# A change to a kernel

A Trainium2 kernel in raw Bass. Each change is traced through the code before it is run; then its result is given, and at the end why.

## The inputs

From the reference program:

~~~python
kernel_name = 'mk_gnn_ffn_d2_gnn_r32_3b1503'
~~~

The reference program's inputs, by name, type and shape:

~~~text
x: float32 [3125, 256]
src: int32 [53125]
dst: int32 [53125]
L0_gnn_W1: float32 [256, 256]
L0_gnn_a1_src: float32 [4, 64]
L0_gnn_a1_dst: float32 [4, 64]
L0_gnn_W2: float32 [256, 256]
L0_gnn_a2_src: float32 [1, 256]
L0_gnn_a2_dst: float32 [1, 256]
L0_ffn_gate_w: float32 [256, 16]
L0_ffn_gate_b: float32 [16]
L0_ffn_w1: float32 [16, 256, 512]
L0_ffn_b1: float32 [16, 512]
L0_ffn_w2: float32 [16, 512, 256]
L0_ffn_b2: float32 [16, 256]
L0_ffn_gamma: float32 [256]
L0_ffn_beta: float32 [256]
L1_gnn_W_qkv: float32 [256, 768]
L1_gnn_b_qkv: float32 [768]
L1_gnn_W_out: float32 [256, 256]
L1_gnn_b_out: float32 [256]
L1_ffn_Wr: float32 [256, 8]
L1_ffn_br: float32 [8]
L1_ffn_ln_g: float32 [8, 256]
L1_ffn_ln_b: float32 [8, 256]
L1_ffn_W1: float32 [8, 256, 1024]
L1_ffn_b1: float32 [8, 1024]
L1_ffn_W2: float32 [8, 1024, 256]
L1_ffn_b2: float32 [8, 256]
~~~

## The kernel

This version passes the check below. Parts that the changes do not touch are left out, as marked.

~~~python
from contextlib import ExitStack, contextmanager
import numpy as np
import concourse.bass as bass
from concourse import mybir
F32 = mybir.dt.float32
I32 = mybir.dt.int32
ALU = mybir.AluOpType
ACT = mybir.ActivationFunctionType
AX = mybir.AxisListType.X
N, D, E = 3125, 256, 53125
W = 125
NW = N // W
NV = NW + 1
NT = E // W
S = 2
TE = S * W
NT2 = (NT + S - 1) // S
GG = 5
G = GG * S
NB = 48
NGRP = NB * GG
NS = NGRP * S
PC = 2
PQ = NGRP // PC
# ... lines 25 to 27 left out
EPS = 1e-5
KC = D // 128
# ... lines 30 to 38 left out
ATT = [dict(H=4, ROW=260), dict(H=1, ROW=257), dict(H=8, ROW=512)]
def build(nc, t):
    with ExitStack() as top:
        def sb(name, shape, dt=F32, stack=top):
            return stack.enter_context(nc.sbuf_tensor(name, shape, dt))
        sems = [[]]
        def sem(name):
            sems[-1].append(nc.alloc_semaphore(name=name))
            return sems[-1][-1]
        def gather_sem(name):
            return top.enter_context(nc.semaphore(name))
        @contextmanager
        def phase():
            sems.append([])
            with ExitStack() as ph:
                yield ph
            mine = sems.pop()
            if mine:
                with nc.Block() as clear:
                    @clear.gpsimd
                    def _(pool):
                        for s in mine:
                            pool.sem_clear(s)
            for s in mine:
                nc.release_semaphore(s)
        v, a, g = nc.vector, nc.scalar, nc.gpsimd
        gate_tab = nc.dram_tensor("gate_tab", (NGRP, TE + 1), F32).ap()
        code_tab = nc.dram_tensor("code_tab", (NS, W), F32).ap()
        srcs_tab = nc.dram_tensor("srcs_tab", (NB, 128, G), I32).ap()
        row_tab = [nc.dram_tensor(f"row_tab{l}", (NV * W, ATT[l]["ROW"]), F32).ap() for l in range(3)]
        head_tab = [nc.dram_tensor(f"head_tab{l}", (NGRP, D + 2 * ATT[l]["H"]), F32).ap() for l in range(3)]
        xn_tab = [nc.dram_tensor(f"xn_tab{f}", (N, D), F32).ap() for f in range(2)]
        y_tab = [nc.dram_tensor(f"y_tab{f}", (2 * N + 128 * FFN[f]["NBLK"], D), F32).ap() for f in range(2)]
        xcur = sb("xcur", [W, NV, D])
        z = sb("z", [W, NV, D])
        ident = sb("ident", [128, 128])
        ones = sb("ones", [128, 128])
# ... lines 76 to 78 left out
        mcode = sb("mcode", [W, S, NGRP])
        first = sb("first", [W, S, NGRP])
        wtab = sb("wtab", [1, NGRP], I32)
# ... lines 82 to 84 left out
        stats = sb("stats", [W, NV, 6])
        mean = sb("mean", [W, NV])
        rstd = sb("rstd", [W, NV])
        lt = [sb(f"lt{k}", [W, NV]) for k in range(3)]
        dwin = sb("dwin", [W, NV, 4])
        def vd(_):
            v.drain()
        def mm(*args, **kw):
            return nc.tensor.matmul(*args, **kw)
        def slot(k, r, more, K):
            return (k + more) % K, r + (k + more) // K
        def over(engine, lo, hi, K, step):
            turns = (hi - lo) // K
            with engine.Fori(0, turns) as i:
                for k in range(K):
# ... lines 100 to 105 stand in the diff
            ends_i = sb("ends_i", [1, 2, NT], I32, ph)
            ends = sb("ends", [1, 2, NT2], F32, ph)
            low = sb("low", [1, 2, NT2], F32, ph)
            span = sb("span", [1, NT2], F32, ph)
            zrow = sb("zrow", [1, NT2], F32, ph)
            stair = sb("stair", [1, 2, NT2], F32, ph)
            tnum = sb("tnum", [1, NT2], F32, ph)
# ... lines 113 to 131 left out
            dco = sb("dco", [PQ, PC, S, W], F32, ph)
            mco = sb("mco", [PQ, PC, S, W], F32, ph)
            u = sb("u", [PQ, PC, S, W], F32, ph)
            hv = sb("hv", [PQ, PC], F32, ph)
# ... lines 136 to 145 stand in the diff
            s_bc = sem("a_bc")
            s_tb = sem("a_tb")
            s_er = gather_sem("a_er")
            s_rows = sem("a_rows")
            s_tr = sem("a_tr")
            s_trd = sem("a_trd")
            s_cols = sem("a_cols")
            s_out = sem("a_out")
            s_hf = sem("a_hf")
            block = ph.enter_context(nc.Block())
            @block.sync
# ... lines 157 to 170 stand in the diff
                pool.wait_ge(s_const, 1)
                g.affine_select(out=ident[:], in_=ones[:], compare_op=ALU.is_equal, fill=0.0, base=0,
                                pattern=[[-1, 128]], channel_multiplier=1).then_inc(s_const, 1)
                g.iota(iota_row[:], pattern=[[1, 128]], base=0, channel_multiplier=0,
                       allow_small_or_imprecise_dtypes=True).then_inc(s_const, 1)
                g.iota(iota_col[:], pattern=[[1, 1]], base=0, channel_multiplier=1,
                       allow_small_or_imprecise_dtypes=True).then_inc(s_const, 1)
                g.iota(tnum[:], pattern=[[1, NT2]], base=0, channel_multiplier=0,
                       allow_small_or_imprecise_dtypes=True).then_inc(s_const, 1)
                g.iota(bnum[:], pattern=[[PQ, PC]], base=0, channel_multiplier=1,
                       allow_small_or_imprecise_dtypes=True).then_inc(s_const, 1)
                pool.wait_ge(s_tb, 1)
                for c in range(PC):
                    for k in range(S):
                        g.indirect_dma_start(out=er_i[:, c, k, :], out_offset=None, in_=t["edges"],
# ... lines 186 to 198 stand in the diff
                        at = k * NGRP + c * PQ
                        for out, src in ((p_t[0], mco[:, c, k, :]), (p_t[1], st[:, c, k, :]),
                                         (p_t[2], er[:, c, k, W + 2:2 * W + 2])):
                            nc.tensor.transpose(out[:, at:at + PQ], src, ident[0:PQ, 0:PQ])
                    nc.tensor.transpose(p_w[:, c * PQ:(c + 1) * PQ], wb[:, c:c + 1], ident[0:PQ, 0:PQ])
# ... lines 204 to 220 stand in the diff
                v.tensor_copy(ends[0:1, 1, 0:NT2 - 1], ends_i[0:1, 1, 1:NT:S])
                vd(v.tensor_copy(ends[0:1, 1, NT2 - 1:NT2], ends_i[0:1, 1, NT - 1:NT]))
                vd(v.tensor_scalar(low[:], ends[:], -(W // 2) * 1.0, 1.0 / W, ALU.add, ALU.mult))
                vd(v.tensor_scalar(ends[:], low[:], MAGIC, None, ALU.add))
                vd(v.tensor_scalar(low[:], ends[:], MAGIC, None, ALU.subtract))
                vd(v.tensor_tensor(span[:], low[0:1, 1, :], low[0:1, 0, :], ALU.subtract))
                vd(v.tensor_tensor_scan(out=stair[0:1, 0, :], data0=span[:], data1=zrow[:], initial=0.0,
# ... lines 228 to 231 left out
                v.drain().then_inc(s_stair, 1)
                dve.wait_ge(s_bc, 1)
# ... lines 234 to 244 left out
                v.tensor_scalar(gone_far[:], row1[:], NT - 1.0, 8192.0, ALU.is_gt, ALU.mult)
                v.drain().then_inc(s_tb, 1)
                vd(v.tensor_tensor(wb[:], wlow[:], bnum[:], ALU.add))
# ... lines 248 to 253 stand in the diff
                dst = er[:, :, :, 1:W + 1]
                vd(v.tensor_tensor(st[:], dst, er[:, :, :, 0:W], ALU.not_equal))
                vd(v.tensor_tensor(st[:, :, 1, 0], st[:, :, 1, 0], gone[:], ALU.max))
                vd(v.tensor_scalar(gate[:, :, 0:TE].rearrange("p c (s w) -> p c s w", s=S), st[:], FAR, None, ALU.mult))
                v.memset(st[:, :, 0, 0:1], 1.0)
                vd(v.tensor_tensor(hd[:], dst, er[:, :, 0:1, 0:1].to_broadcast([PQ, PC, S, W]), ALU.is_equal))
                vd(v.tensor_tensor(dl[:], dst, w125[:].unsqueeze(2).unsqueeze(3).to_broadcast([PQ, PC, S, W]),
                                   ALU.subtract))
# ... lines 262 to 277 left out
                v.drain().then_inc(s_rows, 1)
                v.memset(hrow[:], -2.0)
                vd(v.memset(hr2[:], 1.0))
                dve.wait_ge(s_tr, 1)
                v.tensor_copy(mcode[:].rearrange("p s g -> p (s g)"), p_t[0][:, 0:NS])
# ... lines 283 to 329 stand in the diff
                    rows=None, row_dram=None, frees=None, fetch=None, normed=None):
            nb = (cols + 511) // 512
            with phase() as ph:
                KP = 4
                win = sb(name + "win", [W, KP, D], F32, ph)
                tr = sb(name + "tr", [128, KP, KC, 128], F32, ph)
                p_tr = [ph.enter_context(nc.psum_tensor(f"{name}p_tr{k}", [128, 512], F32)) for k in range(2)]
                p_o = [ph.enter_context(nc.psum_tensor(f"{name}p_o{k}", [128, 512 * nb], F32)) for k in range(2)]
                s_load, s_wts, s_var, s_std = sem(name + "load"), sem(name + "wts"), sem(name + "var"), sem(name + "std")
                s_normed = sem(name + "normed")
                s_slot = sem(name + "slot")
                s_turn = sem(name + "turn")
                s_feat = sem(name + "feat")
                s_prod = sem(name + "prod")
                s_emit = sem(name + "emit")
                s_row = sem2(name + "row")
                block = ph.enter_context(nc.Block())
                @block.sync
                def _(sp):
                    for dst, dram in loads:
                        sp.dma_start(dst, dram, allow_slow_non_contiguous=True).then_inc(s_load, 16)
# ... lines 351 to 355 left out
                    if rows is not None:
                        for k in range(2):
                            sp.sem_inc(s_row[k], 16)
                        with sp.Fori(0, NV // 2) as i:
                            for k in range(2):
                                sp.wait_ge(s_emit, i * 2 + k + 3)
                                sp.dma_start(row_dram[bass.ds(i * (2 * W) + k * W, W), :],
                                             rows[k][:]).then_inc(s_row[k], 16)
                        for k in range(2):
                            sp.wait_ge(s_row[k], 16 * (NV // 2 + 1))
                    sp.wait_ge(s_load, 16 * len(loads))
                @block.scalar
                def _(act):
                    act.sem_inc(s_feat, 2)
                    if norm:
                        norm_sqrt(act, s_var, s_std)
                    def features(j, k, r):
                        act.wait_ge(s_turn, j + 3)
                        act.wait_ge(s_prod, j + 1)
                        a.activation(tr[:, k, :, 0:W],
                                     p_tr[k % 2][:, 0:256].rearrange("p (c w) -> p c w", c=KC)[:, :, 0:W],
                                     ACT.Copy).then_inc(s_feat, 1)
                    over(act, 0, NV, KP, features)
                @block.vector
                def _(dve):
                    dve.sem_inc(s_emit, 2)
# ... lines 382 to 387 left out
                    def fill(j, k):
                        if k == 3 or not isinstance(j, int):
                            dve.wait_ge(s_turn, j - 1)
# ... lines 391 to 406 left out
                def _(pe):
# ... lines 408 to 413 left out
                    def turn(j, k):
                        pe.wait_ge(s_slot, j + 1)
                        pe.wait_ge(s_feat, j + 1)
                        for c in range(KC):
                            last = nc.tensor.transpose(p_tr[k % 2][:, c * 128:c * 128 + W],
                                                       win[:, k, c * 128:(c + 1) * 128], ident[0:W, 0:W])
                        last.then_inc(s_turn, 1)
                    def product(j, k):
                        pe.wait_ge(s_feat, j + 3)
                        pe.wait_ge(s_emit, j + 1)
                        for b in range(nb):
                            c0, c1 = b * 512, min(cols, b * 512 + 512)
                            for c in range(KC):
                                last = mm(p_o[k % 2][0:W, c0:c1], tr[:, k, c, 0:W], wt[:, c, c0:c1],
                                          start=c == 0, stop=c == KC - 1)
                        last.then_inc(s_prod, 1)
# ... lines 430 to 437 left out
        def edges(l, acc, scale):
# ... lines 439 to 441 left out
            GH = GG * H
            K = 3
            KZ = 1 if dots else 3
            PARTS = ((0, 3), (3, GG)) if dots else ((0, GG),)
# ... lines 446 to 451 left out
            with phase() as ph:
# ... lines 453 to 463 left out
                p_q = [ph.enter_context(nc.psum_tensor(f"{name}p_q{k}", [W, 512], F32)) for k in range(NG)]
# ... lines 465 to 500 left out
                def _(sp):
                    def load(n, k, r):
                        sp.wait_ge(s_q, n * NG + NG)
                        sp.dma_start(codet[k][:],
                                     code_tab[bass.ds(n * G, G), :].rearrange("(o g) e -> o (g e)", o=1)
                                     .to_broadcast([W, G * W])).then_inc(s_codes[k], 16)
                        sp.wait_ge(s_mx, n + 1)
                        sp.dma_start(idx[k][:], srcs_tab[bass.ds(n, 1)].rearrange("a p g -> (a p) g")
                                     ).then_inc(s_ld[k], 16)
                        sp.dma_start(gates[k][:],
                                     gate_tab[bass.ds(n * GG, GG), :].unsqueeze(1)
                                     .to_broadcast([GG, H, TE + 1])).then_inc(s_ld[k], 16)
                    over(sp, 0, NB, K, load)
                @block.gpsimd
                def _(pool):
                    def gather(n, k, r):
                        pool.wait_ge(s_ld[k], r * 32 + 32)
                        for q in range(G):
                            pool.wait_ge(s_z, n * G + (q + 1))
                            pool.sem_inc(s_go, 1)
                            g.indirect_dma_start(
                                out=rowbuf[k][:, q, 0:ATT[l]["ROW"]], out_offset=None, in_=row_tab[l],
                                in_offset=bass.IndirectOffsetOnAxis(ap=idx[k][:, q:q + 1], axis=0)
                            ).then_inc(s_rows[k], 16)
                    over(pool, 0, NB, K, gather)
# ... lines 526 to 772 left out
        def merge(l, acc, scale, finish):
            H, RW = ATT[l]["H"], D + 2 * ATT[l]["H"]
            name = f"m{l}_"
            with phase() as ph:
# ... lines 777 to 786 left out
                p_r = ph.enter_context(nc.psum_tensor(name + "p_r", [8, 512], F32))
                p_c = ph.enter_context(nc.psum_tensor(name + "p_c", [PQ, 512], F32))
# ... lines 789 to 797 left out
                def _(sp):
                    sp.dma_start(hrows[:], head_tab[l].rearrange("(c p) r -> p c r", p=PQ)).then_inc(s_in, 16)
                    sp.wait_ge(s_in, 16)
                @block.gpsimd
                def _(pool):
                    g.iota(winof[:], pattern=[[W, NV]], base=0, channel_multiplier=0,
                           allow_small_or_imprecise_dtypes=True).then_inc(s_iota, 1)
                @block.tensor
                def _(pe):
                    pe.sem_inc(s_p, 2)
                    pe.wait_ge(s_in, 16)
                    for c in range(PC):
                        last = nc.tensor.transpose(p_r[0:H, c * PQ:(c + 1) * PQ], hrows[:, c, D + H:RW],
# ... lines 811 to 813 left out
                    for c in range(PC):
                        last = nc.tensor.transpose(p_c[:, c * H:(c + 1) * H], hm[0:H, c * PQ:(c + 1) * PQ],
# ... lines 816 to 818 left out
                    with pe.Fori(0, NV // 2) as i:
                        for k in range(2):
                            pe.wait_ge(s_oh, i * 2 + k + 1)
                            pe.wait_ge(s_ev, i * 2 + k + 1)
                            for c in range(PC):
                                last = mm(p_w[k][:, 0:RW], oh[:, k, c, :], hrows[:, c, :],
# ... lines 825 to 827 left out
                def _(act):
                    act.sem_inc(s_ev, 2)
                    act.wait_ge(s_hx, 1)
                    a.activation(hr[:], hx[:], ACT.Exp, scale=scale).then_inc(s_hr, 1)
                    with act.Fori(0, NV // 2) as i:
                        for k in range(2):
                            act.wait_ge(s_p, i * 2 + k + 3)
                            a.activation(acc2[:, bass.ds(i * 2 + k, 1), :].rearrange("p a b -> p (a b)"),
                                         p_w[k][:, 0:RW], ACT.Copy).then_inc(s_ev, 1)
                    act.wait_ge(s_sh, 1)
                    a.activation(sm[0][:], sm[0][:], ACT.Exp, scale=scale)
                    a.activation(sm[1][:], sm[1][:], ACT.Exp, scale=scale).then_inc(s_ex, 1)
                @block.vector
                def _(dve):
# ... lines 842 to 849 left out
                    dve.wait_ge(s_in, 16)
                    top_m = p_c[:, 0:PC * H].rearrange("p (c h) -> p c h", h=H)
                    v.tensor_tensor(hx[:], hrows[:, :, D + H:RW], top_m, ALU.subtract).then_inc(s_hx, 1)
# ... lines 853 to 860 left out
                    with dve.Fori(0, NV // 2) as i:
                        for k in range(2):
                            dve.wait_ge(s_p, i * 2 + k + 1)
                            for c in range(PC):
                                last = v.tensor_scalar(oh[:, k, c, :], iota_row[0:PQ, 0:W],
                                                       winof[:, bass.ds(i * 2 + k, 1)], hdst[:, c:c + 1],
                                                       ALU.add, ALU.is_equal)
                            last.then_inc(s_oh, 1)
                    dve.wait_ge(s_ev, NV + 2)
# ... lines 870 to 879 left out
                    v.drain().then_inc(s_sh, 1)
# ... lines 881 to 891 left out
                    for c in range(0, NW, 5):
                        for k, ac in enumerate((acc1, ac2)):
                            v.tensor_tensor(part[k][:].rearrange("p w (h d) -> p w h d", h=H),
                                            ac[:, c:c + 5, 0:D].rearrange("p w (h d) -> p w h d", h=H),
                                            sm[k][:, c:c + 5, :].unsqueeze(3).to_broadcast([W, 5, H, D // H]),
                                            ALU.mult)
# ... lines 898 to 906 stand in the diff
            name = f"x{f}_"
            with ExitStack() as keep:
                logit = sb(name + "logit", [W, NV, NE], F32, keep)
                wt2 = [sb(f"{name}wt{k}", [W, NW], F32, keep) for k in range(2)]
                bexp = sb(name + "bexp", [1, NBLK], I32, keep)
                tok = sb(name + "tok", [128, NBLK], I32, keep)
                home = sb(name + "home", [128, NBLK], I32, keep)
                resident = keep.enter_context(ExitStack())
# ... lines 915 to 933 left out
                with phase() as ph:
# ... lines 935 to 956 left out
                    p_slot = ph.enter_context(nc.psum_tensor(name + "p_slot", [128, 512], F32))
                    s_const, s_both, s_ranks, s_dd, s_ee, s_var, s_std, s_again, s_hot, s_slot = [
                        sem(name + n) for n in ("const", "both", "ranks", "dd", "ee", "var", "std", "again",
                                                "hot", "slot")]
                    block = ph.enter_context(nc.Block())
                    @block.gpsimd
                    def _(pool):
                        g.iota(order[:], pattern=[[-1, NE]], base=NE, channel_multiplier=0,
                               allow_small_or_imprecise_dtypes=True).then_inc(s_const, 1)
                        g.iota(steps[:], pattern=[[128, NW]], base=0, channel_multiplier=0,
                               allow_small_or_imprecise_dtypes=True).then_inc(s_const, 1)
                        g.iota(bnum[:], pattern=[[1, NBLK]], base=0, channel_multiplier=0,
                               allow_small_or_imprecise_dtypes=True).then_inc(s_const, 1)
                        g.affine_select(out=lower[:], in_=ones[0:W, 0:W], compare_op=ALU.is_ge, fill=0.0, base=-1,
                                        pattern=[[1, W]], channel_multiplier=-1).then_inc(s_const, 1)
# ... lines 972 to 976 left out
                    def _(sp):
                        if f == 1:
                            sp.wait_ge(s_again, NW)
                            keep_rows(sp)
                        sp.wait_ge(s_xn, 32)
                    @block.tensor
                    def _(pe):
                        pe.wait_ge(s_both, 1)
                        flat = both[:].rearrange("p w e -> p (w e)")
                        mm(p_rank[:, 0:NW * NE], lower[:], flat, start=True, stop=True)
                        mm(p_col[:, 0:NW * NE], ones[0:W, 0:W], flat, start=True, stop=True).then_inc(s_ranks, 1)
                        for q in range(2 * NW):
                            if q % 10 == 0:
                                pe.wait_ge(s_hot, q // 10 + 1)
                            last = mm(p_slot[:, 0:NBLK], lanes[:, q, :], blks[:, q, :],
                                      start=q == 0, stop=q == 2 * NW - 1)
                        last.then_inc(s_slot, 1)
                    @block.scalar
                    def _(act):
                        if f == 1:
                            norm_sqrt(act, s_var, s_std)
                        act.wait_ge(s_dd, 1)
                        a.activation(ee[:], dd[:], ACT.Exp).then_inc(s_ee, 1)
# ... lines 1000 to 1084 left out
                with phase() as ph:
# ... lines 1086 to 1091 left out
                    p_x = [ph.enter_context(nc.psum_tensor(f"{name}p_x{k}", [128, 512], F32)) for k in range(2)]
                    p_h = [ph.enter_context(nc.psum_tensor(f"{name}p_h{k}", [128, max(4, FC), 128], F32)) for k in range(2)]
                    p_y = [ph.enter_context(nc.psum_tensor(f"{name}p_y{k}", [128, 512], F32)) for k in range(2)]
# ... lines 1095 to 1110 left out
                        def load(b, k):
                            ex = sp.value_load(bexp[0:1, bass.ds(b, 1)], min_val=0, max_val=NE - 1)
                            sp.dma_start(pack[k][:], t[f"pack{f}"][bass.ds(ex, 1)].rearrange("a p c -> (a p) c")
                                         ).then_inc(s_w[k], 16)
# ... lines 1115 to 1149 left out
                        def turn(b, k, r):
                            pe.wait_ge(s_xb[k], r * 16 + 16)
                            pe.wait_ge(s_xs, b + 1)
                            for c in range(KC):
                                last = nc.tensor.transpose(p_x[k % 2][:, c * 128:(c + 1) * 128],
                                                           xb[k][:, c * 128:(c + 1) * 128], ident[:])
                            last.then_inc(s_xt, 1)
# ... lines 1157 to 1193 left out
                    def _(act):
                        act.sem_inc(s_hs, 2 * FC)
                        def activate(b, k, r):
                            act.wait_ge(s_w[k], r * 16 + 16)
                            act.wait_ge(s_y, b + 1)
                            for j in range(FC):
                                if j % 4 == 0:
                                    act.wait_ge(s_h, b * FC + (j + 4 + 2 * FC))
                                a.activation(ht[k % 2][:, j, :], p_h[k % 2][:, j, :],
                                             ACT.Relu if f == 0 else ACT.Gelu,
                                             bias=pack[k][:, cf["ob"] + j:cf["ob"] + j + 1]).then_inc(s_hs, 1)
                        over(act, 0, NBLK, KS, activate)
                    @block.vector
                    def _(dve):
                        dve.sem_inc(s_xs, 2)
                        dve.sem_inc(s_ys, 2)
                        def features(b, k, r):
# ... lines 1211 to 1214 left out
                            else:
                                dve.wait_ge(s_w[k], r * 16 + 16)
                                for c in range(KC):
                                    last = v.tensor_scalar(xt[k % 2][:, c, :], p_x[k % 2][:, c * 128:(c + 1) * 128],
# ... lines 1219 to 1248 left out
                with phase() as ph:
                    CH = 5
# ... lines 1251 to 1253 left out
                    s_used, s_g, s_var, s_std, s_out, s_c, s_cen = [
                        sem(name + n) for n in ("used", "gam", "var2", "std2", "out", "c", "cen")]
                    block = ph.enter_context(nc.Block())
                    @block.scalar
                    def _(act):
                        if f == 0:
                            norm_sqrt(act, s_var, s_std)
# ... lines 1261 to 1293 left out
                    def _(sp):
# ... lines 1295 to 1297 left out
                        for c in range(0, NW, CH):
                            for k in range(2):
                                rows = y_tab[f][k * N + c * W:k * N + (c + CH) * W, :].rearrange(
# ... lines 1301 to 1305 left out
                        else:
                            outs = t["out"].rearrange("(w p) d -> p w d", p=W)
                            for w in range(0, NW, 5):
                                sp.wait_ge(s_used, w + 5)
                                split_rows(sp, lambda lo, hi: outs[lo:hi, w:w + 5, :],
                                           lambda lo, hi: xcur[lo:hi, w:w + 5, :], s_out)
                            sp.wait_ge(s_out, 32 * (NW // 5))
                        for c in range(NW // CH):
                            sp.wait_ge(s_got[c], 64)
        with ExitStack() as gat:
# ... lines 1316 to 1363 stand in the diff
                    def finish(c, part, l=l):
                        if l == 0:
                            vd(v.tensor_tensor(part[0][:], part[0][:], part[1][:], ALU.add))
                            v.tensor_scalar(z[:, c:c + 5, :], part[0][:], 0.0, None, ALU.max)
                        else:
                            vd(v.tensor_tensor(part[0][:], part[0][:], part[1][:], ALU.add))
                            v.tensor_tensor(xcur[:, c:c + 5, :], xcur[:, c:c + 5, :], part[0][:], ALU.add)
# ... lines 1371 to 1373 left out
        with phase() as ph:
            wq = sb("wq", [128, KC, 3 * D], F32, ph)
            bq = sb("bq", [W, 3 * D], F32, ph)
            rows = [sb(f"kv{k}", [W, 2 * D], F32, ph) for k in range(2)]
            def emit(j, k, p):
                v.tensor_tensor(z[:, bass.ds(j, 1), :].rearrange("p a b -> p (a b)"), p[0:W, 0:D], bq[:, 0:D], ALU.add)
                return v.tensor_tensor(rows[k][:], p[0:W, D:3 * D], bq[:, D:3 * D], ALU.add)
            project("pq_", z, 3 * D,
                    [(wq[:], t["Wqkv"].rearrange("(c p) o -> p c o", p=128)),
                     (bq[:], t["bqkv"].to_broadcast([W, 3 * D]))], wq, emit,
                    norm=True, rows=rows, row_dram=row_tab[2])
        with phase() as ph:
            RW = D + 2 * ATT[2]["H"]
# ... lines 1387 to 1397 left out
        with phase() as ph:
            wo = sb("wo", [128, KC, D], F32, ph)
            bo = sb("bo", [W, D], F32, ph)
            def add_bias(dve, s_load, s_wts, _):
                dve.wait_ge(s_load, 32)
                v.tensor_tensor(xcur[:], xcur[:], bo[:].unsqueeze(1).to_broadcast([W, NV, D]), ALU.add)
                v.drain().then_inc(s_wts, 1)
            def emit(j, k, p):
                xw = xcur[:, bass.ds(j, 1), :].rearrange("p a b -> p (a b)")
                return v.tensor_tensor(xw, xw, p[0:W, 0:D], ALU.add)
# ... lines 1408 to 1410 left out
def kernel(**inputs):
# ... lines 1412 to 1414 left out
    src, dst = x["src"], x["dst"]
# ... lines 1416 to 1453 left out
~~~

## The check

Each version is built for the chip and then run in the instruction-level simulator with its race detector on. The run must end, and the outputs must be finite and agree with the reference within bounds. A version can fail by a data race, a semaphore race, a deadlock, NaN or inf, wrong values, a read of memory that it has not written, or a refusal by the build. The simulator fills memory that was never written with NaN and refuses most reads of bytes that still belong to an earlier tile.

## Change 1, to the kernel above

~~~diff
--- before.py
+++ after.py
@@ -100,6 +100,115 @@
                     step(i * K + (lo + k), *slot(lo % K, i + lo // K, k, K))
             for n in range(lo + turns * K, hi):
                 step(n, n % K, n // K)
+        def norm_stats(dve, src, s_var, s_std):
+            with dve.Fori(0, 2) as i:
+                for w in range(NV // 2):
+                    window_stats(src, i * (NV // 2) + w)
+            norm_moments(dve, s_var, s_std)
+        def window_stats(src, w):
+            v.bn_stats(stats[:, bass.ds(w, 1), :].rearrange("p a b -> p (a b)"),
+                       src[:, bass.ds(w, 1), :].rearrange("p a b -> p (a b)"))
+        def norm_moments(dve, s_var, s_std, lo=0, hi=NV, turn=1):
+            at = slice(lo, hi)
+            v.drain()
+            v.tensor_tensor(mean[:, at], stats[:, at, 1], stats[:, at, 4], ALU.add)
+            v.tensor_tensor(lt[0][:, at], stats[:, at, 1], stats[:, at, 4], ALU.subtract)
+            vd(v.tensor_tensor(lt[1][:, at], stats[:, at, 2], stats[:, at, 5], ALU.add))
+            v.tensor_scalar(mean[:, at], mean[:, at], 0.5, None, ALU.mult)
+            vd(v.tensor_scalar(lt[2][:, at], lt[0][:, at], 0.25, None, ALU.mult))
+            vd(v.tensor_tensor(lt[0][:, at], lt[0][:, at], lt[2][:, at], ALU.mult))
+            vd(v.tensor_scalar(lt[1][:, at], lt[1][:, at], 1.0 / D, EPS, ALU.mult, ALU.add))
+            v.tensor_tensor(lt[0][:, at], lt[0][:, at], lt[1][:, at], ALU.add)
+            v.drain().then_inc(s_var, 1)
+            dve.wait_ge(s_std, turn)
+            vd(v.reciprocal(rstd[:, at], lt[2][:, at]))
+        def norm_apply(dve, src, dst):
+            with dve.Fori(0, 2) as i:
+                for k in range(NV // 2):
+                    w = i * (NV // 2) + k
+                    v.tensor_scalar(dst[:, bass.ds(w, 1), :].rearrange("p a b -> p (a b)"),
+                                    src[:, bass.ds(w, 1), :].rearrange("p a b -> p (a b)"),
+                                    mean[:, bass.ds(w, 1)], rstd[:, bass.ds(w, 1)],
+                                    ALU.subtract, ALU.mult)
+            v.drain()
+        def norm_sqrt(act, s_var, s_std, lo=0, hi=NV, turn=1):
+            act.wait_ge(s_var, turn)
+            a.activation(lt[2][:, lo:hi], lt[0][:, lo:hi], ACT.Sqrt).then_inc(s_std, 1)
+        def split_rows(sp, out_of, in_of, signal):
+            for lo, hi in ((0, 112), (112, W)):
+                sp.dma_start(out_of(lo, hi), in_of(lo, hi)).then_inc(signal, 16)
+        def gat_rows(l, ph, p_tr, p_o, s_src, evict):
+            H, RW = ATT[l]["H"], D + 2 * ATT[l]["H"]
+            name = f"r{l}_"
+            wnat = sb(name + "wnat", [128, KC, D], F32, ph)
+            wts = sb(name + "wts", [128, KC, RW], F32, ph)
+            amat = sb(name + "amat", [128, KC, 2 * H], F32, ph)
+            tr = [sb(f"{name}tr{k}", [128, KC, 128], F32, ph) for k in range(2)]
+            rows = sb(name + "rows", [W, NW, RW], F32, ph)
+            s_am, s_wld, s_pa, s_wts, s_turn, s_feat, s_prod, s_emit, s_row = [
+                sem(name + n) for n in ("am", "wld", "pa", "wts", "turn", "feat", "prod", "emit", "row")]
+            table = row_tab[l].rearrange("(w p) d -> p w d", p=W)
+            def clear(dve):
+                v.memset(amat[:], 0.0).then_inc(s_am, 1)
+                v.memset(dwin[:, NW, :], 0.0)
+            def load(act):
+                act.dma_start(wnat[:], t[f"W{l}"].rearrange("(c p) i -> p c i", p=128)).then_inc(s_wld, 16)
+                act.dma_start(wts[:, :, 0:D], t[f"WT{l}"].rearrange("(c p) o -> p c o", p=128)).then_inc(s_wld, 16)
+                act.wait_ge(s_am, 1)
+                m = min(128, D // H)
+                for k, nm in enumerate(("src", "dst")):
+                    for o in range(0, D, m):
+                        h = o * H // D
+                        act.dma_start(amat[o % 128:o % 128 + m, o // 128, k * H + h:k * H + h + 1],
+                                      t[f"a{l}_{nm}"][o:o + m, :]).then_inc(s_wld, 16)
+            loads = 16 * (2 + 2 * (D // min(128, D // H)))
+            def columns(pe):
+                pe.wait_ge(s_wld, loads)
+                for ci in range(KC):
+                    for co in range(KC):
+                        last = mm(p_o[0][:, ci * 2 * H:(ci + 1) * 2 * H], wnat[:, co, ci * 128:(ci + 1) * 128],
+                                  amat[:, co, :], start=co == 0, stop=co == KC - 1)
+                last.then_inc(s_pa, 1)
+            def columns_kept(dve):
+                dve.wait_ge(s_pa, 1)
+                v.tensor_copy(wts[:, :, D:RW], p_o[0][:, 0:KC * 2 * H].rearrange("p (c h) -> p c h", c=KC)
+                              ).then_inc(s_wts, 1)
+            def turn(pe, j):
+                pe.wait_ge(s_src, j + 1)
+                if j > 0:
+                    pe.wait_ge(s_feat, j)
+                for c in range(KC):
+                    last = nc.tensor.transpose(p_tr[:, c * 128:c * 128 + W], z[:, j, c * 128:(c + 1) * 128],
+                                               ident[0:W, 0:W])
+                last.then_inc(s_turn, 1)
+            def product(pe, j):
+                if j == 0:
+                    pe.wait_ge(s_wts, 1)
+                pe.wait_ge(s_feat, j + 1)
+                if j >= 2:
+                    pe.wait_ge(s_emit, j - 1)
+                for c in range(KC):
+                    last = mm(p_o[j % 2][0:W, 0:RW], tr[j % 2][:, c, 0:W], wts[:, c, :], start=c == 0, stop=c == KC - 1)
+                last.then_inc(s_prod, 1)
+            def features(act, j):
+                act.wait_ge(s_turn, j + 1)
+                if j >= 2:
+                    act.wait_ge(s_prod, j - 1)
+                a.activation(tr[j % 2][:, :, 0:W],
+                             p_tr[:, 0:256].rearrange("p (c w) -> p c w", c=KC)[:, :, 0:W], evict).then_inc(s_feat, 1)
+            def emit(act, j):
+                act.wait_ge(s_prod, j + 1)
+                a.activation(rows[:, j, :], p_o[j % 2][0:W, 0:RW], ACT.Copy).then_inc(s_emit, 1)
+            def keep(dve):
+                dve.wait_ge(s_emit, NW)
+                v.tensor_copy(dwin[:, 0:NW, 0:H], rows[:, :, D + H:RW])
+            def store(sp, c):
+                sp.wait_ge(s_emit, 5 * c + 5)
+                split_rows(sp, lambda lo, hi: table[lo:hi, 5 * c:5 * c + 5, :],
+                           lambda lo, hi: rows[lo:hi, 5 * c:5 * c + 5, 0:D + H], s_row)
+            def stored(sp):
+                sp.wait_ge(s_row, 32 * (NW // 5))
+            return clear, load, columns, columns_kept, turn, product, features, emit, keep, store, stored
         with phase() as ph:
             def ps(name, shape):
                 return ph.enter_context(nc.psum_tensor(name, shape, F32))
@@ -136,10 +245,18 @@
             hrow = sb("hrow", [8, NGRP + 1], F32, ph)
             hr2 = sb("hr2", [8, NGRP + 1], F32, ph)
             srcp = sb("srcp", [128, NS], I32, ph)
-            p_b = ps("p_b", [PQ, 2, 512])
+            p_b = ps("p_b", [PQ, 512])[:, 0:2 * NT2].rearrange("p (k e) -> p k e", k=2)
             p_t = [ps(f"p_t{k}", [W, 512]) for k in range(3)]
-            p_w = ps("p_w", [1, 512])
-            p_h = ps("p_h", [8, 512])
+            p_wh = ps("p_wh", [8, 512])
+            p_w, p_h = p_wh[0:1, 0:NGRP], p_wh[:, NGRP:2 * NGRP]
+            p_tr = ps("p_tr0", [128, 512])
+            p_o = [ps(f"p_o0{k}", [128, 512]) for k in range(2)]
+            shift = sb("shift", [W, NW], F32, ph)
+            s_x = [sem(f"a_x{c}") for c in range(NW // 5)]
+            s_var, s_std, s_shift = sem("a_var"), sem("a_std"), sem("a_shift")
+            s_norm = sem("a_norm")
+            clear, load, columns, columns_kept, turn, product, features, emit, keep, store, stored = gat_rows(
+                0, ph, p_tr, p_o, s_norm, ACT.Copy)
             s_in = sem("a_in")
             s_const = sem("a_const")
             s_stair = sem("a_stair")
@@ -157,14 +274,20 @@
             def _(sp):
                 for k in range(2):
                     sp.dma_start(ends_i[0:1, k, :], t["ends"][k:k + 1, :]).then_inc(s_in, 16)
-                sp.dma_start(xcur[:, 0:NW, :], t["x"].rearrange("(w p) d -> p w d", p=W)).then_inc(s_in, 16)
+                x_rows = t["x"].rearrange("(w p) d -> p w d", p=W)
+                for c in range(NW // 5):
+                    split_rows(sp, lambda lo, hi: xcur[lo:hi, 5 * c:5 * c + 5, :],
+                               lambda lo, hi: x_rows[lo:hi, 5 * c:5 * c + 5, :], s_x[c])
                 sp.wait_ge(s_rows, 1)
                 sp.dma_start(gate_tab.rearrange("(c p) e -> p c e", p=PQ), gate[:]).then_inc(s_out, 16)
                 sp.dma_start(code_tab.rearrange("(c p s) e -> p c s e", p=PQ, s=S), dco[:]).then_inc(s_out, 16)
                 sp.wait_ge(s_cols, 1)
                 sp.dma_start(srcs_tab.rearrange("n p g -> p n g"),
                              srcp[:].rearrange("p (n g) -> p n g", g=G)).then_inc(s_out, 16)
+                for c in range(NW // 5):
+                    store(sp, c)
                 sp.wait_ge(s_out, 16 * 3)
+                stored(sp)
             @block.gpsimd
             def _(pool):
                 g.memset(ones[:], 1.0).then_inc(s_const, 1)
@@ -186,13 +309,7 @@
                                              in_offset=bass.IndirectOffsetOnAxis(ap=tb_i[:, c, k:k + 1], axis=0)
                                              ).then_inc(s_er, 16)
                 pool.wait_ge(s_er, 16 * PC * S)
-            @block.tensor
-            def _(pe):
-                pe.wait_ge(s_const, 6)
-                pe.wait_ge(s_stair, 1)
-                for k in range(2):
-                    last = mm(p_b[:, k, 0:NT2], ones[0:1, 0:PQ], stair[0:1, k, :], start=True, stop=True)
-                last.then_inc(s_bc, 1)
+            def turn_tables(pe):
                 pe.wait_ge(s_rows, 1)
                 for c in range(PC):
                     for k in range(S):
@@ -204,17 +321,55 @@
                     last = mm(p_h[:, c * PQ:(c + 1) * PQ], hdst[:, c:c + 1].to_broadcast([PQ, 8]),
                               ident[0:PQ, 0:PQ], start=True, stop=True)
                 last.then_inc(s_tr, 1)
+            @block.tensor
+            def _(pe):
+                pe.wait_ge(s_const, 6)
+                pe.wait_ge(s_stair, 1)
+                for k in range(2):
+                    last = mm(p_b[:, k, 0:NT2], ones[0:1, 0:PQ], stair[0:1, k, :], start=True, stop=True)
+                last.then_inc(s_bc, 1)
+                columns(pe)
+                turn(pe, 0)
+                for j in range(NW):
+                    if j + 1 < NW:
+                        turn(pe, j + 1)
+                    product(pe, j)
+                    if j == 17:
+                        turn_tables(pe)
                 pe.wait_ge(s_hf, 1)
                 for c in range(PC):
                     last = nc.tensor.transpose(p_b[:, 0, c:c + 1], hr2[0:1, c * PQ:(c + 1) * PQ],
                                                ident[0:1, 0:1])
                 last.then_inc(s_trd, 1)
+                pe.wait_ge(s_hf, 1)
+                for c in range(PC):
+                    last = nc.tensor.transpose(p_b[:, 0, c:c + 1], hr2[0:1, c * PQ:(c + 1) * PQ],
+                                               ident[0:1, 0:1])
+                last.then_inc(s_trd, 1)
+            @block.scalar
+            def _(act):
+                load(act)
+                norm_sqrt(act, s_var, s_std, 0, NW)
+                def normal(j):
+                    a.activation(z[:, j, :], xcur[:, j, :], ACT.Identity, scale=rstd[:, j:j + 1],
+                                 bias=shift[:, j:j + 1]).then_inc(s_norm, 1)
+                act.wait_ge(s_shift, 1)
+                normal(0)
+                normal(1)
+                features(act, 0)
+                for j in range(NW):
+                    if j + 2 < NW:
+                        normal(j + 2)
+                    if j + 1 < NW:
+                        features(act, j + 1)
+                    emit(act, j)
             @block.vector
             def _(dve):
+                clear(dve)
                 v.memset(xcur[:, NW, :], 0.0)
                 v.memset(srcp[:], 0.0)
                 vd(v.memset(zrow[:], 0.0))
-                dve.wait_ge(s_in, 48)
+                dve.wait_ge(s_in, 32)
                 dve.wait_ge(s_const, 6)
                 v.tensor_scalar(iota_neg[:], iota_col[:], -1.0, None, ALU.mult)
                 v.tensor_copy(ends[0:1, 0, :], ends_i[0:1, 0, 0:NT:S])
@@ -248,6 +403,14 @@
                 vd(v.tensor_tensor(wb[:], wb[:], bfirst[:], ALU.subtract))
                 vd(v.tensor_scalar(wb[:], wb[:], float(NW), None, ALU.min))
                 vd(v.tensor_scalar(w125[:], wb[:], float(W), None, ALU.mult))
+                columns_kept(dve)
+                for c in range(NW // 5):
+                    dve.wait_ge(s_x[c], 32)
+                    for w in range(5 * c, 5 * c + 5):
+                        v.bn_stats(stats[:, w, :], xcur[:, w, :])
+                norm_moments(dve, s_var, s_std, 0, NW)
+                vd(v.tensor_tensor(shift[:], mean[:, 0:NW], rstd[:, 0:NW], ALU.mult))
+                v.tensor_scalar(shift[:], shift[:], -1.0, None, ALU.mult).then_inc(s_shift, 1)
                 dve.wait_ge(s_er, 16 * PC * S)
                 vd(v.tensor_copy(er[:], er_i[:]))
                 v.memset(gate[:], FAR)
@@ -283,47 +446,15 @@
                 v.tensor_copy(first[:].rearrange("p s g -> p (s g)"), p_t[1][:, 0:NS])
                 v.tensor_copy(srcp[0:W, :].rearrange("p (g s) -> p s g", s=S),
                               p_t[2][:, 0:NS].rearrange("p (s g) -> p s g", s=S))
-                v.tensor_copy(wtab[:], p_w[:, 0:NGRP])
-                v.tensor_copy(hrow[:, 1:NGRP + 1], p_h[:, 0:NGRP])
+                v.tensor_copy(wtab[:], p_w)
+                v.tensor_copy(hrow[:, 1:NGRP + 1], p_h)
                 v.drain().then_inc(s_cols, 1)
                 vd(v.tensor_tensor(hr2[:, 0:NGRP], hrow[:, 1:NGRP + 1], hrow[:, 0:NGRP], ALU.not_equal))
                 v.tensor_scalar(hgate[:], hr2[:], FAR, None, ALU.mult)
                 v.drain().then_inc(s_hf, 1)
                 dve.wait_ge(s_trd, 1)
                 v.tensor_copy(hfirst[:], p_b[:, 0, 0:PC])
-        def norm_stats(dve, src, s_var, s_std):
-            with dve.Fori(0, 2) as i:
-                for w in range(NV // 2):
-                    window_stats(src, i * (NV // 2) + w)
-            norm_moments(dve, s_var, s_std)
-        def window_stats(src, w):
-            v.bn_stats(stats[:, bass.ds(w, 1), :].rearrange("p a b -> p (a b)"),
-                       src[:, bass.ds(w, 1), :].rearrange("p a b -> p (a b)"))
-        def norm_moments(dve, s_var, s_std):
-            v.drain()
-            v.tensor_tensor(mean[:], stats[:, :, 1], stats[:, :, 4], ALU.add)
-            v.tensor_tensor(lt[0][:], stats[:, :, 1], stats[:, :, 4], ALU.subtract)
-            vd(v.tensor_tensor(lt[1][:], stats[:, :, 2], stats[:, :, 5], ALU.add))
-            v.tensor_scalar(mean[:], mean[:], 0.5, None, ALU.mult)
-            vd(v.tensor_scalar(lt[2][:], lt[0][:], 0.25, None, ALU.mult))
-            vd(v.tensor_tensor(lt[0][:], lt[0][:], lt[2][:], ALU.mult))
-            vd(v.tensor_scalar(lt[1][:], lt[1][:], 1.0 / D, EPS, ALU.mult, ALU.add))
-            v.tensor_tensor(lt[0][:], lt[0][:], lt[1][:], ALU.add)
-            v.drain().then_inc(s_var, 1)
-            dve.wait_ge(s_std, 1)
-            vd(v.reciprocal(rstd[:], lt[2][:]))
-        def norm_apply(dve, src, dst):
-            with dve.Fori(0, 2) as i:
-                for k in range(NV // 2):
-                    w = i * (NV // 2) + k
-                    v.tensor_scalar(dst[:, bass.ds(w, 1), :].rearrange("p a b -> p (a b)"),
-                                    src[:, bass.ds(w, 1), :].rearrange("p a b -> p (a b)"),
-                                    mean[:, bass.ds(w, 1)], rstd[:, bass.ds(w, 1)],
-                                    ALU.subtract, ALU.mult)
-            v.drain()
-        def norm_sqrt(act, s_var, s_std):
-            act.wait_ge(s_var, 1)
-            a.activation(lt[2][:], lt[0][:], ACT.Sqrt).then_inc(s_std, 1)
+                keep(dve)
         def sem2(name):
             return [sem(f"{name}{k}") for k in range(2)]
         def project(name, src, cols, loads, wt, emit, norm=False, dve_first=None, pe_first=None,
@@ -898,9 +1029,6 @@
                         v.drain()
                         finish(c, part)
                         v.drain()
-        def split_rows(sp, out_of, in_of, signal):
-            for lo, hi in ((0, 112), (112, W)):
-                sp.dma_start(out_of(lo, hi), in_of(lo, hi)).then_inc(signal, 16)
         def experts(f):
             cf = FFN[f]
             NE, FC, NBLK = cf["E"], cf["FC"], cf["NBLK"]
@@ -1316,48 +1444,49 @@
             for l in range(2):
                 H, RW = ATT[l]["H"], D + 2 * ATT[l]["H"]
                 src = z if l == 0 else None
-                with phase() as ph:
-                    wnat = sb(f"wnat{l}", [128, KC, D], F32, ph)
-                    wts = sb(f"wts{l}", [128, KC, RW], F32, ph)
-                    amat = sb(f"amat{l}", [128, KC, 2 * H], F32, ph)
-                    rows = [sb(f"grow{l}_{k}", [W, D + H], F32, ph) for k in range(2)]
-                    p_a = ph.enter_context(nc.psum_tensor(f"p_a{l}", [128, 512], F32))
-                    s_pa, s_am, s_ld2 = sem(f"s_pa{l}"), sem(f"s_am{l}"), sem(f"s_al{l}")
-                    def dve_first(dve, s_load, s_wts, _):
-                        dve.wait_ge(s_pa, 1)
-                        v.tensor_copy(wts[:, :, D:RW], p_a[:, 0:KC * 2 * H].rearrange("p (c h) -> p c h", c=KC))
-                        v.drain().then_inc(s_wts, 1)
-                    def pe_first(pe, _):
-                        for ci in range(KC):
-                            for co in range(KC):
-                                last = mm(p_a[:, ci * 2 * H:(ci + 1) * 2 * H], wnat[:, co, ci * 128:(ci + 1) * 128],
-                                          amat[:, co, :], start=co == 0, stop=co == KC - 1)
-                        last.then_inc(s_pa, 1)
-                    with nc.Block() as pre:
-                        @pre.vector
-                        def _(dve):
-                            v.memset(amat[:], 0.0)
-                            v.drain().then_inc(s_am, 1)
-                        @pre.sync
-                        def _(sp):
-                            sp.wait_ge(s_am, 1)
-                            n = 0
-                            for k, nm in enumerate(("src", "dst")):
-                                for h in range(H):
-                                    for o in range(h * (D // H), (h + 1) * (D // H), min(128, D // H)):
-                                        m = min(128, D // H)
-                                        sp.dma_start(amat[o % 128:o % 128 + m, o // 128, k * H + h:k * H + h + 1],
-                                                     t[f"a{l}_{nm}"][o:o + m, :]).then_inc(s_ld2, 16)
-                                        n += 1
-                            sp.wait_ge(s_ld2, 16 * n)
-                    def emit(j, k, p):
-                        v.tensor_copy(rows[k][:], p[0:W, 0:D + H])
-                        return v.tensor_copy(dwin[:, bass.ds(j, 1), 0:H].rearrange("p a b -> p (a b)"),
-                                             p[0:W, D + H:RW])
-                    project(f"p{l}_", z, RW,
-                            [(wnat[:], t[f"W{l}"].rearrange("(c p) i -> p c i", p=128)),
-                             (wts[:, :, 0:D], t[f"WT{l}"].rearrange("(c p) o -> p c o", p=128))], wts, emit,
-                            norm=l == 0, dve_first=dve_first, pe_first=pe_first, rows=rows, row_dram=row_tab[l])
+                if l == 1:
+                    with phase() as ph:
+                        wnat = sb(f"wnat{l}", [128, KC, D], F32, ph)
+                        wts = sb(f"wts{l}", [128, KC, RW], F32, ph)
+                        amat = sb(f"amat{l}", [128, KC, 2 * H], F32, ph)
+                        rows = [sb(f"grow{l}_{k}", [W, D + H], F32, ph) for k in range(2)]
+                        p_a = ph.enter_context(nc.psum_tensor(f"p_a{l}", [128, 512], F32))
+                        s_pa, s_am, s_ld2 = sem(f"s_pa{l}"), sem(f"s_am{l}"), sem(f"s_al{l}")
+                        def dve_first(dve, s_load, s_wts, _):
+                            dve.wait_ge(s_pa, 1)
+                            v.tensor_copy(wts[:, :, D:RW], p_a[:, 0:KC * 2 * H].rearrange("p (c h) -> p c h", c=KC))
+                            v.drain().then_inc(s_wts, 1)
+                        def pe_first(pe, _):
+                            for ci in range(KC):
+                                for co in range(KC):
+                                    last = mm(p_a[:, ci * 2 * H:(ci + 1) * 2 * H], wnat[:, co, ci * 128:(ci + 1) * 128],
+                                              amat[:, co, :], start=co == 0, stop=co == KC - 1)
+                            last.then_inc(s_pa, 1)
+                        with nc.Block() as pre:
+                            @pre.vector
+                            def _(dve):
+                                v.memset(amat[:], 0.0)
+                                v.drain().then_inc(s_am, 1)
+                            @pre.sync
+                            def _(sp):
+                                sp.wait_ge(s_am, 1)
+                                n = 0
+                                for k, nm in enumerate(("src", "dst")):
+                                    for h in range(H):
+                                        for o in range(h * (D // H), (h + 1) * (D // H), min(128, D // H)):
+                                            m = min(128, D // H)
+                                            sp.dma_start(amat[o % 128:o % 128 + m, o // 128, k * H + h:k * H + h + 1],
+                                                         t[f"a{l}_{nm}"][o:o + m, :]).then_inc(s_ld2, 16)
+                                            n += 1
+                                sp.wait_ge(s_ld2, 16 * n)
+                        def emit(j, k, p):
+                            v.tensor_copy(rows[k][:], p[0:W, 0:D + H])
+                            return v.tensor_copy(dwin[:, bass.ds(j, 1), 0:H].rearrange("p a b -> p (a b)"),
+                                                 p[0:W, D + H:RW])
+                        project(f"p{l}_", z, RW,
+                                [(wnat[:], t[f"W{l}"].rearrange("(c p) i -> p c i", p=128)),
+                                 (wts[:, :, 0:D], t[f"WT{l}"].rearrange("(c p) o -> p c o", p=128))], wts, emit,
+                                norm=l == 0, dve_first=dve_first, pe_first=pe_first, rows=rows, row_dram=row_tab[l])
                 with phase() as ph:
                     acc = sb(f"acc{l}", [W + 1, NV, RW], F32, ph)
                     edges(l, acc, 1.0)
~~~

### Trace

1. The hunks, in order.
 - Helpers: the norm functions and `split_rows` move up. `norm_moments` and `norm_sqrt` gain `lo, hi, turn`. `gat_rows` is new, with `wnat`, `wts`, `amat`, `tr`, `rows` and nine semaphores.
 - Allocations: `p_b` shrinks to one bank, `p_w` and `p_h` share `p_wh`, and `p_tr`, two `p_o`, `shift`, `s_x[0..4]`, `s_var`, `s_std`, `s_shift`, `s_norm` are new.
 - SP: `x` arrives in five chunks; `store` and `stored` are added.
 - PE: `turn_tables` becomes a function; columns, turns and products are added; the `s_hf` transpose group stands there, followed by a second copy of it.
 - ACT: a new block. DVE: `clear`, the wait on `s_in` drops from 48 to 32, then `columns_kept`, stats, shift and `keep`.
 - Copies of `p_w` and `p_h` use the views; `split_rows` goes from its old place; the layer loop projects only for `l == 1`.

2. PSUM space. Banks: `p_b` 1, `p_t` 3, `p_wh` 1, `p_tr` 1, `p_o` 2, which is 8 of 8. `NT = 425`, `NT2 = 213`, so `p_b` needs 426 of 512 columns. `NGRP = 240`, so `p_wh` needs 480. Everything fits.

3. Does a start flag in a shared bank destroy data? The two `p_b` matmuls both carry `start=True`, and `p_w` and `p_h` writes share a bank. The Trainium skill (PSUM) says `first_mm` clears bits over the bank and leaves data. Each of these outputs is finished by one instruction, so nothing later accumulates. In `columns`, each `ci` group finishes both `co` steps before the next starts. Closed.

4. Load counts. For `l = 0`, `H = 4`, `m = 64`: `o` is 0, 64, 128, 192 for each of src and dst, so 8 small DMAs plus 2 large give 160. `loads = 16 * (2 + 2 * 4) = 160`. The `amat` DMAs follow `act.wait_ge(s_am, 1)`, met by the memset itself. `s_in` now has only the two `ends` DMAs, 32, and the DVE waits for 32. Each `s_x[c]` gets 32 from two DMAs and is waited at 32, its full total.

5. Normalisation handshake. `norm_moments(dve, s_var, s_std, 0, NW)` drains, writes `lt[0][:, 0:25]`, increments `s_var`; ACT writes `lt[2]` and increments `s_std`; the DVE waits and computes `rstd` with a drain. `shift` is drained between its two writes, and the second increments `s_shift`, which ACT waits for before `normal(0)`. `xcur` chunks were loaded before the stats. Ordered.

6. PE and ACT pipeline by hand. First trips: ACT does normals 0 and 1, so `s_norm = 2`. PE `turn(0)` writes `p_tr`, `s_turn = 1`. `features(0)` reads it, `s_feat = 1`. PE `turn(1)` waits for `s_feat >= 1`, then `product(0)` waits for `s_wts` and `s_feat >= 1`. ACT `normal(2)`, `features(1)` at `s_turn >= 2`, `emit(0)` at `s_prod >= 1`. Middle, `j = 12`: `turn(13)` waits for `s_feat >= 13`, `product(12)` for `s_emit >= 11`, which frees `p_o[0]` from emit 10. `features(13)` waits for `s_prod >= 12`, meaning product 11 has read `tr[1]`. Last, `j = 24`: no turn; `product(24)` waits for `s_feat >= 25` and `s_emit >= 23`. No cycle and no overwritten slot.

7. Can `turn_tables` at `j == 17` block for ever? It waits for `s_rows`. The DVE reaches that increment after the gathers, `s_pa`, `s_x` and `s_std`. `s_pa` came from `columns`, earlier on PE, and `s_std` from ACT before its loop. Nothing awaited lies behind `j == 17`. Closed.

8. Stores and `keep`. `store(sp, c)` waits for `s_emit >= 5c + 5`; for `c = 4` that is 25. `s_row` totals 160 and `stored` waits for 32 * 5 = 160. `keep` waits for 25 and reads `rows` only, which the DMAs also only read. Closed.

9. Window 25. `store` writes 25 windows of `row_tab[0]`, not 26, and `normal` writes only `z[:, 0:25]`. The second projection walks `NV` windows of `z`. Whether `z[:, 25]` had or has a writer depends on left-out lines. `dwin[:, NW, :]` is zeroed by `clear`. No finding can rest on this; it remains a minor risk.

10. The end of the PE block. The group is
 `pe.wait_ge(s_hf, 1)`, two transposes `p_b[:, 0, c:c + 1]` from `hr2`, `last.then_inc(s_trd, 1)`,
 and then the same lines appear again as added lines. With `PC = 2`, PE writes `p_b[:, 0, 0]` and `p_b[:, 0, 1]`, and `s_trd` becomes 1. The second `s_hf` wait is already satisfied, since `s_hf` stays at 1 and nothing clears it. PE therefore goes on to write columns 0 and 1 again, and `s_trd` becomes 2.

11. Who reads meanwhile? The DVE has `dve.wait_ge(s_trd, 1)`, then `v.tensor_copy(hfirst[:], p_b[:, 0, 0:PC])`. The first increment releases it. The question is whether anything places this read before or after the second pair of transposes. The DVE gives no increment between `s_hf` and its copy that PE waits for, and PE waits for none. The DVE wait asks for 1, not 2. After the copy comes only `keep`, waiting on `s_emit`. So a PE write and a DVE read of the same bytes are unordered. The Trainium skill (PSUM) also says TensorE write against VectorE read of one bank × quadrant at once raises `PSUM_COLLISION`, so identical values do not make it harmless.

12. Might this count as a semaphore race instead? Both increments of `s_trd` come from the same engine in program order, and the wait for 1 is always met by the first. The clear comes after the block. The fault is in memory, not in the semaphore.

13. Weighing. The pipeline, counts and banks hold. The repeated transpose group leaves the `p_b` write against the `hfirst` read unordered on every schedule, inside the first phase, ahead of any effect of step 9. The forecast is a data race on `p_b`, reported in the first phase.

Verdict before the run: it fails with a data race (chance of passing: 4 in 100).

### Result

The version failed with a data race.

~~~text
PsumBankConflict: PSUM bank conflict (core 0): DVE READ(p_b) and the earlier PE WRITE(p_b) both use PSUM bank 0, partitions 0-31, and nothing orders them: the earlier instruction is PE instruction #126 and engine DVE is only synchronized with PE instructions through #124.
Prior Instruction I-340 :  PE Matmult out=[dt.float32@p_b_set+1:[[512, 120], [1, 1]]] in=[dt.float32@ident_set:[[128, 1], [1, 1]], dt.float32@hr2_set+120:[[241, 1], [1, 120]]] start_tensor_calc=True stop_tensor_calc=True is_transpose=True tile_size=(32, 128) tile_position=(0, 0)  update:S[a_trd]++1
Current Instruction I-686 : DVE TensorCopy wait:S[a_trd]>=1 out=[dt.float32@hfirst_set:[[2, 120], [1, 2]]] in=[dt.float32@p_b_set:[[512, 120], [1, 2]]] 
~~~

## Trying a fix

Steps 10 and 11 found it. PE #126, writing `p_b` column 1 from `hr2` offset 120, ends the repeated transpose group; `S[a_trd]>=1` synchronizes the DVE copy into `hfirst` only through #124, the first group's end. The added repeat must go.

~~~diff
--- before.py
+++ after.py
@@ -337,9 +337,4 @@
                     if j == 17:
                         turn_tables(pe)
-                pe.wait_ge(s_hf, 1)
-                for c in range(PC):
-                    last = nc.tensor.transpose(p_b[:, 0, c:c + 1], hr2[0:1, c * PQ:(c + 1) * PQ],
-                                               ident[0:1, 0:1])
-                last.then_inc(s_trd, 1)
                 pe.wait_ge(s_hf, 1)
                 for c in range(PC):
~~~

With one transpose group left, the only increment of `s_trd` follows both columns, so the wait for 1 covers every late write to `p_b` and no PE write follows it. No wait needs a count of 2, and bank use is unchanged. The remaining risk is a fault that the stop hid, chiefly window 25 of `z`, which `normal` no longer writes and whose other writers may stand in left-out lines. That risk looks small. Chance of passing: 90 in 100.

The patched version read memory that it had not written, or went out of bounds.

~~~text
RuntimeError: Attempt to read data for sbuf tensor z (id: 7) accessed memory that's uninitialized
~~~

### A second try, on top of the first

The stop at `hfirst` is gone; a second fault that it hid now shows, at `z`. `NW` is 25 and `NV` is 26. The change writes `z` only through `normal(j)`, j from 0 to 24, and the layer-0 `finish` again covers windows 0 to 24. Before, layer 0 ran `project` with `norm=l == 0`, and `norm_apply` writes windows 0 to 25. Dropping that call left window 25 without a printed writer. The message names no reader; likely it is the layer-1 `project`, which takes `z` with the norm off and walks `NV` windows. A repair has to write window 25. The old value was zero, from `xcur[:, NW, :]` normalised, so a memset beside that one restores it; shortening the shared `project` would touch its other callers.

~~~diff
--- before.py
+++ after.py
@@ -363,4 +363,5 @@
                 clear(dve)
                 v.memset(xcur[:, NW, :], 0.0)
+                v.memset(z[:, NW, :], 0.0)
                 v.memset(srcp[:], 0.0)
                 vd(v.memset(zrow[:], 0.0))
~~~

The memset gives every partition and column of window 25 the old zero. In the first phase ACT writes and PE reads only windows 0 to 24, so it meets no other access there, and the drain after `zrow` and the end of the block stand before later readers. No count or space changes. Window 25 of `row_tab[0]` also stays unwritten, but sources below `N` should not reach it; that remains the main risk. Chance of passing: 88 in 100.

The patched version passed the check.

The runs confirm that both faults are gone under the check; the patched version was not run on a chip. One deletion and one memset cure them, add no wait and give up nothing of the change but the repeated group. Which instruction read `z`, and that `project` called `norm_apply` on it, are guesses at left-out lines. "which `normal` no longer writes" is false: `normal` is new. Whether the values in window 25 of `z` can reach an output is not printed, so the memset is known only to satisfy the check.

## Why change 1 failed

The first rule is on the Trainium skill's PSUM page: a TensorE write and a VectorE read of one bank × quadrant at once raise `PSUM_COLLISION`, and colliding reads mostly return wrong data. A chip is exposed too whenever the two overlap, even though the rewritten values are identical; not run. Before the change there was one transpose group, so the increment that the DVE waits for followed every late write to `p_b`.

The second rule is the check's: for most kinds of read, a buffer must be written over the whole range that a later phase reads. `normal` and `finish` stop at window 24, while `z` has `NV` windows. What protected window 25 before was likely the layer-0 `project` with its norm on, which the change drops; where it calls `norm_apply` is left out. `clear` zeroes the last window of `dwin`, but had no such line for `z`.

The trace in hindsight. The forecast was right, for the right cause. Steps 10 and 11 decided it. The phrase "nothing clears it" in step 10 holds within the block; `phase()` clears `s_hf` with `pool.sem_clear(s)` only after it. The recounted numbers of steps 2, 4, 6 and 8 hold: 8 banks, 426 and 480 columns, 160, 25 and 160. Step 7 partly rests on left-out DVE lines before `s_rows`. Step 9 saw the second fault but set it aside: "No finding can rest on this; it remains a minor risk." The run without the repeated group then stopped at unwritten memory of `z`, and the patched version, which adds only the memset of window 25, passed. So the doubt deserved more weight: removing the group alone does not pass.

To carry over. When a rewritten engine block repeats a wait, write and increment group, count the increments against the consumer's wait: a wait for 1 covers only the first group, and a later PE write to the same PSUM bank and quadrant is unordered with the read, even if the values are the same, unless another wait orders the two. When a change replaces a pass over all windows by one over fewer, find who writes the rest before a later phase reads it.
